# A change to a kernel

A Trainium2 kernel in raw Bass. Each change is traced through the code before it is run; then its result is given, and at the end why.

## The inputs

From the reference program:

~~~python
kernel_name = 'mk_adj_preln_d2_adj_256_de66d6'
_drawn_inputs = setup_inputs
def setup_inputs(seed: int = 0):
    np.random.seed(seed)
    _w = jnp.asarray
    def _rec_inputs():
        import jax
        import jax.numpy as jnp
        _gk = jax.random.key(seed)
        x = -0.0005146 + 1 * jax.random.normal(jax.random.fold_in(_gk, 1), (8, 2048, 256), jnp.float32)
        _w = (1.0 + jnp.arange(2048, dtype=jnp.float32)) ** -0.5
        _w = _w / _w.mean()
        _pij = jnp.clip(0.015625 * _w[:, None] * _w[None, :], 0.0, 1.0)
        _a = jax.random.uniform(jax.random.fold_in(_gk, 2), (8, 2048, 2048)) < _pij
        adj = _a.astype(jnp.int32)
        return x, adj
    x, adj = _rec_inputs()
    def _L0_gnn_setup():
        import jax, jax.numpy as jnp
        import numpy as np
        B, N, C, OUT, S = (4, 2048, 256, 256, 25)
        DENSITY = 0.008
        key = jax.random.key(seed)
        kA, kX, kW = jax.random.split(key, 3)
        A = jax.random.bernoulli(kA, DENSITY, (B, N, N)).astype(jnp.int32)
        X = jax.random.normal(kX, (B, N, C), dtype=jnp.float32)
        W = jax.random.normal(kW, (2 * C, OUT), dtype=jnp.float32) * np.float32(1.0 / np.sqrt(2 * C))
        b = jnp.zeros((OUT,), dtype=jnp.float32)
        return {'A': A, 'X': X, 'W': W, 'b': b}
    _L0_gnn_all = _L0_gnn_setup()
    _L0_gnn_in = {k: v for k, v in _L0_gnn_all.items() if k in ('W', 'b', )}
    del _L0_gnn_all
    def _L1_gnn_setup():
        import jax, jax.numpy as jnp
        import numpy as np
        NEG_BIG = -9000000000000000.0
        ALPHA = 0.2
        key = jax.random.key(seed)
        k1, k2, k3, k4 = jax.random.split(key, 4)
        B, N, Fin, Fout = (8, 2048, 256, 256)
        h = jax.random.normal(k1, (B, N, Fin), dtype=jnp.float32)
        adj = jax.random.randint(k2, (B, N, N), 0, 2, dtype=jnp.int32)
        limW = 1.414 * np.sqrt(6.0 / (Fin + Fout))
        W = jax.random.uniform(k3, (Fin, Fout), jnp.float32, -limW, limW)
        lima = 1.414 * np.sqrt(6.0 / (2 * Fout + 1))
        a = jax.random.uniform(k4, (2 * Fout, 1), jnp.float32, -lima, lima)
        return {'h': h, 'adj': adj, 'W': W, 'a': a}
    _L1_gnn_all = _L1_gnn_setup()
    _L1_gnn_in = {k: v for k, v in _L1_gnn_all.items() if k in ('W', 'a', )}
    del _L1_gnn_all
    return {
        "x": x,
        "adj": adj,
        "L0_gnn_W": _L0_gnn_in["W"],
        "L0_gnn_b": _L0_gnn_in["b"],
        "L1_gnn_W": _L1_gnn_in["W"],
        "L1_gnn_a": _L1_gnn_in["a"],
    }
def setup_inputs(seed=0):
    import zlib
    import numpy as np
    out = dict(_drawn_inputs(seed))
    spreads = {'L0_gnn_b': (0.0, 0.1)}
    factors = {}
    for name, (base, spread) in spreads.items():
        noise = np.random.default_rng([zlib.crc32(name.encode()), seed]).standard_normal(out[name].shape)
        drawn = base * np.exp(spread * noise) if base else spread * noise
        out[name] = jnp.asarray(drawn.astype(out[name].dtype))
    for name, factor in factors.items():
        out[name] = (out[name] * factor).astype(out[name].dtype)
    return out
~~~

## The kernel

This version passes the check below. Lines that stand in the diff are not repeated here, as marked.

~~~python
from contextlib import ExitStack
import concourse.bass as bass
from concourse import mybir
P = 128
GRAPHS, NODES, CH = 8, 2048, 256
PICKS = 25
TILES_PER_GRAPH = NODES // P
TILES = GRAPHS * TILES_PER_GRAPH
TABLE_ROWS = NODES + 1
TABLE_GRAPHS = 3
ZERO_RUN = (TABLE_GRAPHS - 1) * TABLE_ROWS * CH // P
ROUNDS = (PICKS + 7) // 8
# ... lines 13 to 21 stand in the diff
CHUNKS = NODES // 512
PHASES = [
# ... lines 24 to 35 stand in the diff
        if end - first == 2:
            body(first, 0, even)
            body(first + 1, 1, odd)
            continue
        with eng.Fori(0, (end - first) // 2) as pair:
            body(pair * 2 + first, 0, even)
            body(pair * 2 + (first + 1), 1, odd)
def wait(eng, sem, count):
    if not isinstance(count, int) or count > 0:
        eng.wait_ge(sem, count)
def hold(eng, sem, count):
    eng.wait_ge(sem, count)
    eng.nop(nofuse=True)
def in_slot(tile, slot):
    return (tile - slot) // 2 + 1
def graph_layers(nc, x, adj, w0, b0, w1, a1, out):
    fp32, bf16 = mybir.dt.float32, mybir.dt.bfloat16
    i32, u32 = mybir.dt.int32, mybir.dt.uint32
    ALU = mybir.AluOpType
    ACT = mybir.ActivationFunctionType
    AX = mybir.AxisListType
    x_rows = x.rearrange("g n c -> (g n) c")
    adj_rows = adj.rearrange("g n m -> (g n) m")
    out_rows = out.rearrange("g n c -> (g n) c")
    table = nc.dram_tensor("table", [TABLE_GRAPHS * TABLE_ROWS, CH], fp32, kind="Internal").ap()
    x1_rows = nc.dram_tensor("x1_rows", [GRAPHS * NODES, CH], fp32, kind="Internal").ap()
    def tile_rows(rows, tile):
        return rows[bass.ds(tile * P, P), :]
    def table_tile(tile):
        graph_slot = tile // TILES_PER_GRAPH % TABLE_GRAPHS
        return table[bass.ds(graph_slot * TABLE_ROWS + tile % TILES_PER_GRAPH * P, P), :]
    with ExitStack() as ctx:
        def sb(name, shape, dt=fp32):
            return ctx.enter_context(nc.sbuf_tensor(name, shape, dt))
        def ps(name, shape, dt=fp32):
            return ctx.enter_context(nc.psum_tensor(name, shape, dt))
        def sem(name):
            return ctx.enter_context(nc.semaphore(name))
        def sem2(name):
            return [sem(f"{name}{i}") for i in range(2)]
        ident = sb("ident", [P, P])
        ident_b = sb("ident_b", [P, P], bf16)
        ones = sb("ones", [P, P])
        byte_w = sb("byte_w", [P, P // GROUP], bf16)
        group_base = sb("group_base", [P, GROUPS])
        group_bits = sb("group_bits", [P, TOP, GROUP], i32)
        group_off = sb("group_off", [P, TOP, GROUP], i32)
        table_base = sb("table_base", [P, 9])
        w0_sb = sb("w0_sb", [P, 4, CH])
        b0_sb = sb("b0_sb", [1, CH])
        w1s = sb("w1s", [P, 2, CH + 1])
        wa = sb("wa", [P, 4])
        w2_bc = sb("w2_bc", [P, 2, P])
        ln_stats = sb("ln_stats", [P, NORM_LEAD, 6])
        ln_mv = sb("ln_mv", [P, NORM_LEAD, 2])
        ln_var = sb("ln_var", [P, NORM_LEAD])
        ln_root = sb("ln_root", [P, NORM_LEAD])
        ln_err = sb("ln_err", [P, NORM_LEAD])
        ln_scale = sb("ln_scale", [P, 2, 2])
        ln_shift = sb("ln_shift", [P, 2, 2])
        first_scale = sb("first_scale", [P, NORM_LEAD])
        first_shift = sb("first_shift", [P, NORM_LEAD])
        x_norm = sb("x_norm", [P, 2, CH])
        h_out = sb("h_out", [P, 2, CH])
        adj_pick = sb("adj_pick", [P, NODES], i32)
        is_nbr = sb("is_nbr", [P, NODES], bf16)
        is_nbr_t = sb("is_nbr_t", [P, TILES_PER_GRAPH, P], bf16)
        group_val = sb("group_val", [P, 2, GROUPS])
        top_val = sb("top_val", [P, TOP])
        top_int = sb("top_int", [P, TOP], i32)
        top_col = sb("top_col", [P, TOP], i32)
        nbr_bits = sb("nbr_bits", [P, TOP, GROUP], i32)
        col_keys = sb("col_keys", [P, TOP, GROUP])
        keys = sb("keys", [P, 2, TOP * GROUP])
        top_keys = sb("top_keys", [P, TOP])
        picks = sb("picks", [P, 2, PICKS], u32)
        rows = sb("rows", [P, 2, PICKS * CH])
        x_upd = sb("x_upd", [P, 2, CH])
        h_upd = sb("h_upd", [P, 2, CH])
        agg = sb("agg", [P, CH])
        ha_t = sb("ha_t", [P, 4, P])
        x1 = sb("x1", [P, 2, CH])
        h2 = sb("h2", [P, CH])
        h2_t = sb("h2_t", [P, 2, P])
        wh = sb("wh", [P, 2 * TILES_PER_GRAPH, CH + 1])
        s1 = sb("s1", [P, 2 * TILES_PER_GRAPH])
        s2 = sb("s2", [P, 2 * NODES])
        adj_att = sb("adj_att", [P, NODES], i32)
# ... lines 124 to 130 stand in the diff
        prob_t = sb("prob_t", [P, CHUNKS, 4, P])
        inv_sum = sb("inv_sum", [P, 1])
        x1_att = sb("x1_att", [P, 2, CH])
        result = sb("result", [P, 2, CH])
        zeros = wh[:].rearrange("p t c -> p (t c)")[:, 0:ZERO_RUN]
        first_x = rows[:, 0, 0:NORM_LEAD * CH].rearrange("p (t c) -> p t c", c=CH)
        first_h = rows[:, 1, 0:NORM_LEAD * CH].rearrange("p (t c) -> p t c", c=CH)
        a_bc, a_prod = e[:, 0, 0:2 * CH], e[:, 0, 2 * CH:3 * CH]
        ident_zero = e[:, 1, 0:P]
        group_base_i = adj_pick[:, 0:GROUPS]
        table_base_i = adj_pick[:, GROUPS:GROUPS + 9]
        update_ps = ps("update_ps", [P, 512])
        y_ps, wh_ps, s2_ps = update_ps[:, 0:CH], update_ps[:, 0:CH + 1], update_ps[:, CH + 128:CH + 256]
        nbr_ps = [ps(f"nbr_ps{i}", [P, 8, P], bf16) for i in range(2)]
        byte_ps = ps("byte_ps", [P, 512])
        pt_ps = [ps(f"pt_ps{i}", [P, 4, P]) for i in range(2)]
        att_ps = ps("att_ps", [P, 512])
        weights_loaded, x_first_loaded = sem("weights_loaded"), [sem(f"x_first_loaded{i}") for i in range(3)]
        pool_made, dve_consts_made, wa_made = sem("pool_made"), sem("dve_consts_made"), sem("wa_made")
        ident_made, first_shift_made = sem("ident_made"), sem("first_shift_made")
        zeros_made, zero_stored = sem("zeros_made"), sem("zero_stored")
        x_norm_loaded, adj_pick_loaded, x_upd_loaded = sem2("x_norm_loaded"), sem("adj_pick_loaded"), sem2("x_upd_loaded")
        h_upd_loaded, adj_att_loaded, x1_att_loaded = sem2("h_upd_loaded"), sem("adj_att_loaded"), sem2("x1_att_loaded")
        rows_loaded = sem2("rows_loaded")
        h_stored, x1_stored, result_stored = sem2("h_stored"), sem2("x1_stored"), sem2("result_stored")
        dve_done = sem("dve_done")
        ln_shift_made, h_made = sem("ln_shift_made"), sem("h_made")
        nbr_made, nbr_ps_made, nbr_t_made, byte_made = sem("nbr_made"), sem("nbr_ps_made"), sem("nbr_t_made"), sem("byte_made")
        vals_made, picks_made = sem("vals_made"), sem("picks_made")
        agg_made, ha_ps_made, ha_t_made, y_made = sem("agg_made"), sem("ha_ps_made"), sem("ha_t_made"), sem("y_made")
        x1_made, h2_made, h2_ps_made, h2_t_made = sem("x1_made"), sem("h2_made"), sem("h2_ps_made"), sem("h2_t_made")
        wh_ps_made, s2_made = sem("wh_ps_made"), sem("s2_made")
        s2_cur_made, mask_made, masked_made = sem("s2_cur_made"), sem("mask_made"), sem("masked_made")
        pre_made, neg_max_made, prob_made = sem("pre_made"), sem("neg_max_made"), sem("prob_made")
        pt_ps_made, pt_made, att_made = sem("pt_ps_made"), sem("pt_made"), sem("att_made")
        result_made = sem("result_made")
        block = ctx.enter_context(nc.Block())
        @block.sync
        def _(sp):
            third = NORM_LEAD // 3
            for i, loaded in enumerate(x_first_loaded):
                sp.dma_start(first_x[:, i * third:(i + 1) * third, :],
                             x_rows[i * third * P:(i + 1) * third * P, :].rearrange("(t p) c -> p t c", p=P)
                             ).then_inc(loaded, 16)
            sp.dma_start(w1s[:, :, 0:CH], w1.rearrange("(k p) o -> p k o", p=P)).then_inc(weights_loaded, 16)
            sp.dma_start(a_bc, a1.rearrange("n a -> a n").broadcast_to([P, 2 * CH])).then_inc(weights_loaded, 16)
            sp.dma_start(w0_sb[:], w0.rearrange("(k p) o -> p k o", p=P)).then_inc(weights_loaded, 16)
            sp.dma_start(b0_sb[:], b0.rearrange("(a n) -> a n", a=1)).then_inc(weights_loaded, 16)
            sp.wait_ge(zeros_made, 1)
            sp.dma_start(table[NODES:TABLE_ROWS, :], zeros[0:1, 0:CH]).then_inc(zero_stored, 16)
            others = table[TABLE_ROWS:TABLE_GRAPHS * TABLE_ROWS, :].rearrange("r c -> (r c)")
            sp.dma_start(others.rearrange("(p f) -> p f", p=P), zeros).then_inc(zero_stored, 16)
            def step(k, slot, stages):
                nrm, upd, att = k + NORM_LEAD, k - UPDATE_LAG, k - ATTEND_LAG
                if "p" in stages:
                    if isinstance(k, int) and k == 0:
                        sp.wait_ge(dve_consts_made, 2)
                    wait(sp, nbr_made, k)
                    sp.dma_start(adj_pick[:], tile_rows(adj_rows, k)).then_inc(adj_pick_loaded, 16)
                if "a" in stages:
                    wait(sp, mask_made, att)
                    sp.dma_start(adj_att[:], tile_rows(adj_rows, att)).then_inc(adj_att_loaded, 16)
                if "u" in stages:
                    wait(sp, x1_made, upd - 1)
                    sp.dma_start(x_upd[:, slot, :], tile_rows(x_rows, upd)).then_inc(x_upd_loaded[slot], 16)
                    wait(sp, ha_ps_made, upd - 1)
                    wait(sp, h_stored[slot], in_slot(upd, slot) * 16)
                    sp.dma_start(h_upd[:, slot, :], table_tile(upd)).then_inc(h_upd_loaded[slot], 16)
                if "a" in stages:
                    wait(sp, result_made, att - 1)
                    wait(sp, x1_stored[slot], in_slot(att, slot) * 16)
                    sp.dma_start(x1_att[:, slot, :], tile_rows(x1_rows, att)).then_inc(x1_att_loaded[slot], 16)
                if "n" in stages:
                    wait(sp, h_made, nrm - 1)
                    sp.dma_start(x_norm[:, slot, :], tile_rows(x_rows, nrm)).then_inc(x_norm_loaded[slot], 16)
            run_steps(sp, step)
            for stored in (*h_stored, *x1_stored, *result_stored):
                sp.wait_ge(stored, TILES // 2 * 16)
            sp.wait_ge(zero_stored, 32)
        @block.gpsimd
        def _(pool):
            pool.memset(ident_zero, 0.0).then_inc(pool_made, 1)
            pool.memset(ones[:], 1.0).then_inc(pool_made, 1)
            pool.memset(byte_w[:], 0.0).then_inc(pool_made, 1)
            pool.iota(group_base_i, [[-GROUPS, GROUPS]], base=GROUPS * GROUPS, channel_multiplier=0).then_inc(pool_made, 1)
            pool.iota(table_base_i, [[0, 3], [TABLE_ROWS, TABLE_GRAPHS]], base=NODES,
                      channel_multiplier=0).then_inc(pool_made, 1)
            pool.iota(group_off[:], [[0, TOP], [1, GROUP]], base=0, channel_multiplier=0).then_inc(pool_made, 1)
            for o in range(GROUP):
                pool.memset(group_bits[:, :, o:o + 1], 1 << (GROUP - 1 - o)).then_inc(pool_made, 1)
            pool.wait_ge(pool_made, 14)
            pool.affine_select(out=ident[:], in_=ident_zero, compare_op=ALU.not_equal, fill=1.0, base=0,
                               pattern=[[-1, P]], channel_multiplier=1).then_inc(pool_made, 1)
            for o in range(GROUP):
                pool.affine_select(out=byte_w[:], in_=byte_w[:], compare_op=ALU.not_equal,
                                   fill=float(1 << (GROUP - 1 - o)), base=-o,
                                   pattern=[[-GROUP, P // GROUP]], channel_multiplier=1).then_inc(pool_made, 1)
                pool.wait_ge(pool_made, 16 + o)
            pool.wait_ge(zero_stored, 32)
            def step(k, slot, stages):
                if "p" in stages:
                    graph = k // TILES_PER_GRAPH
                    for stored in h_stored:
                        pool.wait_ge(stored, (graph + 1) * (TILES_PER_GRAPH // 2 * 16))
                    if isinstance(k, int) and k == 1:
                        for stored in h_stored:
                            pool.wait_ge(stored, NORM_LEAD // 2 * 16)
                    wait(pool, agg_made, k - 1)
                    hold(pool, picks_made, k + 1)
                    for i in range(PICKS):
                        pool.indirect_dma_start(
                            out=rows[:, slot, i * CH:(i + 1) * CH], out_offset=None, in_=table,
                            in_offset=bass.IndirectOffsetOnAxis(ap=picks[:, slot, i:i + 1], axis=0),
                        ).then_inc(rows_loaded[slot], 16)
# ... lines 245 to 283 stand in the diff
            dve.tensor_copy(group_base[:], group_base_i).then_inc(dve_consts_made, 1)
            dve.tensor_copy(table_base[:], table_base_i).then_inc(dve_consts_made, 1)
            dve.tensor_copy(ident_b[:], ident[:]).then_inc(dve_consts_made, 1)
            dve.wait_ge(weights_loaded, 64)
# ... lines 288 to 295 stand in the diff
                                  ALU.mult).then_inc(dve_consts_made, 1)
# ... lines 297 to 389 stand in the diff
            act.wait_ge(first_shift_made, 1)
            for tile in range(NORM_LEAD):
                act.activation(first_h[:, tile, :], first_x[:, tile, :], ACT.Relu, bias=first_shift[:, tile:tile + 1],
                               scale=first_scale[:, tile:tile + 1]).then_inc(h_made, 1)
                if tile == TILES_PER_GRAPH:
                    act.wait_ge(zero_stored, 32)
                    for stored in h_stored:
                        act.wait_ge(stored, TILES_PER_GRAPH // 2 * 16)
# ... lines 398 to 404 stand in the diff
                        if half == 0:
# ... lines 406 to 439 stand in the diff
                    act.activation(h2[:], x1[:, slot, :], ACT.Relu, bias=ln_shift[:, slot, 1:2],
                                   scale=ln_scale[:, slot, 1:2]).then_inc(h2_made, 1)
                    act.dma_start(tile_rows(x1_rows, upd), x1[:, slot, :]).then_inc(x1_stored[slot], 16)
                    act.wait_ge(h2_ps_made, upd + 1)
                    wait(act, wh_ps_made, upd)
                    act.activation(h2_t[:].rearrange("p j n -> p (j n)"), update_ps[:, 0:2 * P],
                                   ACT.Copy).then_inc(h2_t_made, 1)
                if "n" in stages:
                    act.wait_ge(ln_shift_made, k + 1)
                    wait(act, h_stored[slot], (in_slot(nrm, slot) - 1) * 16)
                    act.activation(h_out[:, slot, :], x_norm[:, slot, :], ACT.Relu, bias=ln_shift[:, slot, 0:1],
                                   scale=ln_scale[:, slot, 0:1]).then_inc(h_made, 1)
                    act.wait_ge(h_made, nrm + 1)
                    act.dma_start(table_tile(nrm), h_out[:, slot, :]).then_inc(h_stored[slot], 16)
                if "u" in stages:
                    place = upd % (2 * TILES_PER_GRAPH)
                    act.wait_ge(wh_ps_made, upd + 1)
                    act.activation(wh[:, bass.ds(place, 1), 0:CH], wh_ps[:, 0:CH], ACT.Copy)
                    act.activation(s1[:, bass.ds(place, 1)], wh_ps[:, CH:CH + 1], ACT.Copy)
                    act.activation(s2[:, bass.ds(place * P, P)], s2_ps, ACT.Copy).then_inc(s2_made, 1)
            run_steps(act, step)
        @block.tensor
        def _(pe):
            pe.wait_ge(pool_made, 23)
# ... lines 464 to 470 stand in the diff
                        wait(pe, nbr_t_made, (k - 1) * 2 + half + 1)
                        for j in range(8):
                            col = (8 * half + j) * P
                            last = pe.transpose(nbr_ps[half][:, j, :], is_nbr[:, col:col + P], ident_b[:])
                        last.then_inc(nbr_ps_made, 1)
                    wait(pe, vals_made, k)
                    pe.wait_ge(nbr_t_made, k * 2 + 2)
                    width = P // GROUP
                    for j in range(TILES_PER_GRAPH):
# ... lines 480 to 485 stand in the diff
                    pe.wait_ge(agg_made, upd + 1)
                    for j in range(4):
                        half = (h_upd[:, slot, :] if j < 2 else agg[:])[:, j % 2 * P:(j % 2 + 1) * P]
                        last = pe.transpose(update_ps[:, j * P:(j + 1) * P], half, ident[:])
                    last.then_inc(ha_ps_made, 1)
                    pe.wait_ge(ha_t_made, upd + 1)
# ... lines 492 to 521 stand in the diff
                    for j in range(2):
                        last = pe.transpose(update_ps[:, j * P:(j + 1) * P], h2[:, j * P:(j + 1) * P], ident[:])
                    last.then_inc(h2_ps_made, 1)
                    pe.wait_ge(h2_t_made, upd + 1)
                    for j in range(2):
                        pe.matmul(wh_ps, h2_t[:, j, :], w1s[:, j, :], start=j == 0, stop=j == 1)
                    for j in range(2):
                        last = pe.matmul(s2_ps, w2_bc[:, j, :], h2_t[:, j, :], start=j == 0, stop=j == 1)
                    last.then_inc(wh_ps_made, 1)
            run_steps(pe, step)
_INS = ["x", "adj", "L0_gnn_W", "L0_gnn_b", "L1_gnn_W", "L1_gnn_a"]
def kernel(**inputs):
    import numpy as np
    import concourse.bacc as bacc
    from concourse.bass_utils import run_bass_kernel_spmd
    nc = bacc.Bacc("TRN2", target_bir_lowering=False, num_devices=1)
    arrays, args = {}, []
    for name in _INS:
        array = np.ascontiguousarray(inputs[name])
        arrays[name] = array
        args.append(nc.dram_tensor(name, array.shape, mybir.dt.from_np(array.dtype), kind="ExternalInput").ap())
    out = nc.dram_tensor("out", (GRAPHS, NODES, CH), mybir.dt.float32, kind="ExternalOutput").ap()
    graph_layers(nc, *args, out)
    ran = run_bass_kernel_spmd(nc, [arrays], core_ids=[0])
    return ran.results[0]["out"]
~~~

## The check

Each version is built for the chip and then run in the instruction-level simulator with its race detector on. The run must end, and the outputs must be finite and agree with the reference within bounds. A version can fail by a data race, a semaphore race, a deadlock, NaN or inf, wrong values, a read of memory that it has not written, or a refusal by the build. The simulator fills memory that was never written with NaN and refuses most reads of bytes that still belong to an earlier tile.

## Change 1, to the kernel above

~~~diff
--- before.py
+++ after.py
@@ -13,9 +13,12 @@
 GROUP = 8
 GROUPS = NODES // GROUP
 TOP = 8 * ROUNDS
-NORM_LEAD, UPDATE_LAG, ATTEND_LAG, RESULT_LAG = 18, 2, 18, 19
+NORM_LEAD, UPDATE_LAG, ATTEND_LAG, MULTIPLY_LAG, RESULT_LAG = 18, 2, 18, 19, 20
 LN_EPS = 1e-5
 NEWTON_STEPS = 3
+ROOT_PARTS = 2 + 3 * NEWTON_STEPS
+NORM_PARTS = ROOT_PARTS + 3
+KEY_PARTS = 5 + 2 * ROUNDS
 ROOT_GUESS = 0x5F3759DF
 LEAKY_SLOPE = 0.2
 NEG_BIG = -9e15
@@ -24,12 +27,14 @@
     (0, 2, "np", "np"),
     (2, 4, "npu", "npu"),
     (4, 18, "npu", "npu"),
-    (18, 20, "npua", "npuar"),
-    (20, 110, "npuar", "npuar"),
-    (110, 128, "puar", "puar"),
-    (128, 130, "uar", "uar"),
-    (130, 146, "ar", "ar"),
-    (146, 148, "r", ""),
+    (18, 20, "npuca", "npucam"),
+    (20, 22, "npucamr", "npucamr"),
+    (22, 110, "npucamr", "npucamr"),
+    (110, 128, "pucamr", "pucamr"),
+    (128, 130, "ucamr", "ucamr"),
+    (130, 132, "camr", "amr"),
+    (132, 146, "amr", "amr"),
+    (146, 148, "mr", "r"),
 ]
 def run_steps(eng, body):
     for first, end, even, odd in PHASES:
@@ -124,7 +129,6 @@
         off_mask = sb("off_mask", [P, NODES], bf16)
         s2_cur = sb("s2_cur", [P, NODES])
         row_max = sb("row_max", [P, 1])
-        s1_cur = sb("s1_cur", [P, 2])
         e = sb("e", [P, 2, NODES])
         neg_pre = sb("neg_pre", [P, 1])
         neg_max = sb("neg_max", [P, 2])
@@ -245,39 +249,41 @@
             run_steps(pool, step)
         @block.vector
         def _(dve):
-            done = [0]
-            def own(instruction):
+            dones = [0]
+            def done(instruction):
                 instruction.then_inc(dve_done, 1)
-                done[0] += 1
-                dve.wait_ge(dve_done, done[0])
+                dones[0] += 1
+                return dones[0]
+            def after(count):
+                dve.wait_ge(dve_done, count)
             def restart():
+                after(dones[0])
                 dve.sem_clear(dve_done)
-                done[0] = 0
-            def largest(top, values):
-                for n in range(ROUNDS):
-                    eight = top[:, 8 * n:8 * n + 8]
-                    own(dve.max(eight, values[:, n % 2, :]))
-                    if n < ROUNDS - 1:
-                        own(dve.match_replace(values[:, 1 - n % 2, :], eight, values[:, n % 2, :], 0.0))
-            def norm_scale(scale, columns):
+                dones[0] = 0
+            def norm_root(part, scale, columns):
                 var, root, err = ln_var[:, columns], ln_root[:, columns], ln_err[:, columns]
-                own(dve.tensor_scalar(var, ln_mv[:, columns, 1], LN_EPS, None, ALU.add))
-                own(dve.tensor_scalar(root.bitcast(i32), var.bitcast(i32), -0.5, float(ROOT_GUESS), ALU.mult, ALU.add))
-                for i in range(NEWTON_STEPS):
-                    own(dve.tensor_tensor(err, root, root, ALU.mult))
-                    own(dve.scalar_tensor_tensor(err, err, -0.5, var, ALU.mult, ALU.mult))
-                    own(dve.scalar_tensor_tensor(scale if i == NEWTON_STEPS - 1 else root, err, 1.5, root,
-                                                 ALU.add, ALU.mult))
+                if part == 0:
+                    return dve.tensor_scalar(var, ln_mv[:, columns, 1], LN_EPS, None, ALU.add)
+                if part == 1:
+                    return dve.tensor_scalar(root.bitcast(i32), var.bitcast(i32), -0.5, float(ROOT_GUESS),
+                                             ALU.mult, ALU.add)
+                if part % 3 == 2:
+                    return dve.tensor_tensor(err, root, root, ALU.mult)
+                if part % 3 == 0:
+                    return dve.scalar_tensor_tensor(err, err, -0.5, var, ALU.mult, ALU.mult)
+                return dve.scalar_tensor_tensor(scale if part == ROOT_PARTS - 1 else root, err, 1.5, root,
+                                                ALU.add, ALU.mult)
             dve.memset(zeros, 0.0).then_inc(zeros_made, 1)
             for tile in range(NORM_LEAD):
                 if tile % (NORM_LEAD // 3) == 0:
                     dve.wait_ge(x_first_loaded[tile // (NORM_LEAD // 3)], 16)
                 last = dve.bn_stats(ln_stats[:, tile, :], first_x[:, tile, :])
-            own(last)
+            after(done(last))
             for tile in range(NORM_LEAD):
                 last = dve.bn_aggr(ln_mv[:, tile, :], ln_stats[:, tile, :])
-            own(last)
-            norm_scale(first_scale[:], slice(0, NORM_LEAD))
+            after(done(last))
+            for part in range(ROOT_PARTS):
+                after(done(norm_root(part, first_scale[:], slice(0, NORM_LEAD))))
             dve.scalar_tensor_tensor(first_shift[:], ln_mv[:, :, 0], -1.0, first_scale[:], ALU.mult,
                                      ALU.mult).then_inc(first_shift_made, 1)
             dve.wait_ge(pool_made, 23)
@@ -288,8 +294,8 @@
             for half in range(2):
                 for k in range(2):
                     n = 2 * half + k
-                    own(dve.tensor_tensor(a_prod, w1s[:, k, 0:CH], a_bc[:, half * CH:(half + 1) * CH], ALU.mult))
-                    own(dve.tensor_reduce(out=wa[:, n:n + 1], in_=a_prod, axis=AX.X, op=ALU.add))
+                    after(done(dve.tensor_tensor(a_prod, w1s[:, k, 0:CH], a_bc[:, half * CH:(half + 1) * CH], ALU.mult)))
+                    after(done(dve.tensor_reduce(out=wa[:, n:n + 1], in_=a_prod, axis=AX.X, op=ALU.add)))
             for k in range(2):
                 dve.tensor_copy(w1s[:, k, CH:CH + 1], wa[:, k:k + 1]).then_inc(dve_consts_made, 1)
                 dve.tensor_scalar(w2_bc[:, k, :], ones[:], wa[:, 2 + k:3 + k], None,
@@ -297,93 +303,141 @@
             dve.wait_ge(zero_stored, 32)
             dve.memset(wh[:, :, CH:CH + 1], 1.0).then_inc(dve_consts_made, 1)
             dve.wait_ge(dve_consts_made, 8)
+            restart()
             def step(k, slot, stages):
                 nrm, upd, att, res = k + NORM_LEAD, k - UPDATE_LAG, k - ATTEND_LAG, k - RESULT_LAG
-                restart()
                 if "p" in stages:
                     wait(dve, nbr_ps_made, k * 2)
                     dve.wait_ge(adj_pick_loaded, (k + 1) * 16)
                     dve.tensor_scalar(is_nbr[:], adj_pick[:], 0, None, ALU.not_equal).then_inc(nbr_made, 1)
+                if "r" in stages:
+                    dve.wait_ge(att_made, res + 1)
+                    inv = done(dve.reciprocal(inv_sum[:], att_ps[:, CH:CH + 1]))
                 if "a" in stages:
                     dve.wait_ge(adj_att_loaded, (att + 1) * 16)
                     dve.tensor_scalar(off_mask[:], adj_att[:], 0, NEG_BIG, ALU.is_le,
                                       ALU.mult).then_inc(mask_made, 1)
+                if "r" in stages:
+                    dve.wait_ge(x1_att_loaded[slot], in_slot(res, slot) * 16)
+                    wait(dve, result_stored[slot], (in_slot(res, slot) - 1) * 16)
+                    after(inv)
+                    dve.scalar_tensor_tensor(result[:, slot, :], att_ps[:, 0:CH], inv_sum[:], x1_att[:, slot, :],
+                                             ALU.mult, ALU.add).then_inc(result_made, 1)
+                def maximum(part):
+                    quarter = slice(part * CH // 4, (part + 1) * CH // 4)
+                    return dve.tensor_reduce(
+                        out=agg[:, quarter], in_=rows[:, slot, :].rearrange("p (k c) -> p c k", c=CH)[:, quarter, :],
+                        axis=AX.X, op=ALU.max)
+                if "u" in stages:
+                    dve.wait_ge(rows_loaded[slot], in_slot(upd, slot) * (PICKS * 16))
+                    wait(dve, ha_ps_made, upd)
+                    maximum(0)
+                    maximum(1)
+                if "p" in stages:
+                    dve.wait_ge(byte_made, k + 1)
+                    based = done(dve.scalar_tensor_tensor(group_val[:, 1, :], byte_ps[:, 0:GROUPS], 0.0, group_base[:],
+                                                          ALU.is_gt, ALU.mult))
+                if "u" in stages:
+                    maximum(2)
+                if "p" in stages:
+                    after(based)
+                    dve.tensor_tensor(group_val[:, 0, :], group_val[:, 1, :], byte_ps[:, 0:GROUPS],
+                                      ALU.add).then_inc(vals_made, 1)
+                if "u" in stages:
+                    maximum(3).then_inc(agg_made, 1)
+                if "a" in stages:
                     dve.wait_ge(mask_made, att + 1)
                     wait(dve, pt_ps_made, (att - 1) * CHUNKS)
-                    hold(dve, s2_cur_made, att + 1)
+                    if "c" in stages:
+                        dve.wait_ge(s2_cur_made, att + 1)
+                    dve.nop(nofuse=True)
                     dve.tensor_tensor_reduce(out=e[:, slot, :], in0=s2_cur[:], in1=off_mask[:], scale=1.0,
                                              scalar=-3.0e38, op0=ALU.add, op1=ALU.max,
                                              accum_out=row_max[:]).then_inc(masked_made, 1)
-                if "u" in stages:
-                    dve.wait_ge(rows_loaded[slot], in_slot(upd, slot) * (PICKS * 16))
-                    wait(dve, ha_ps_made, upd)
-                    dve.tensor_reduce(out=agg[:], in_=rows[:, slot, :].rearrange("p (k c) -> p c k", c=CH),
-                                      axis=AX.X, op=ALU.max).then_inc(agg_made, 1)
-                if "r" in stages:
-                    dve.wait_ge(att_made, res + 1)
-                    own(dve.reciprocal(inv_sum[:], att_ps[:, CH:CH + 1]))
-                    dve.wait_ge(x1_att_loaded[1 - slot], in_slot(res, 1 - slot) * 16)
-                    wait(dve, result_stored[1 - slot], (in_slot(res, 1 - slot) - 1) * 16)
-                    dve.scalar_tensor_tensor(result[:, 1 - slot, :], att_ps[:, 0:CH], inv_sum[:],
-                                             x1_att[:, 1 - slot, :], ALU.mult, ALU.add).then_inc(result_made, 1)
+                if "p" in stages:
+                    hold(dve, vals_made, k + 1)
+                    for n in range(ROUNDS):
+                        eight = top_val[:, 8 * n:8 * n + 8]
+                        now, then = group_val[:, n % 2, :], group_val[:, 1 - n % 2, :]
+                        grouped = done(dve.max(eight, now))
+                        if n < ROUNDS - 1:
+                            after(grouped)
+                            after(done(dve.match_replace(then, eight, now, 0.0)))
                 if "a" in stages:
                     dve.wait_ge(masked_made, att + 1)
+                    pre = done(dve.tensor_scalar(neg_pre[:], row_max[:], s1[:, bass.ds(att % (2 * TILES_PER_GRAPH), 1)],
+                                                 -1.0, ALU.add, ALU.mult))
                     dve.wait_ge(pre_made, att + 1)
-                    own(dve.tensor_scalar(neg_pre[:], row_max[:], s1_cur[:, slot:slot + 1], -1.0, ALU.add, ALU.mult))
                     dve.scalar_tensor_tensor(e[:, slot, :], e[:, slot, :], LEAKY_SLOPE, e[:, slot, :], ALU.mult, ALU.max)
                     wait(dve, prob_made, att - 1)
+                    after(pre)
                     dve.scalar_tensor_tensor(neg_max[:, slot:slot + 1], neg_pre[:], LEAKY_SLOPE, neg_pre[:], ALU.mult,
                                              ALU.min).then_inc(neg_max_made, 1)
-                if "p" in stages:
-                    dve.wait_ge(byte_made, k + 1)
-                    own(dve.scalar_tensor_tensor(group_val[:, 1, :], byte_ps[:, 0:GROUPS], 0.0, group_base[:],
-                                                 ALU.is_gt, ALU.mult))
-                    dve.tensor_tensor(group_val[:, 0, :], group_val[:, 1, :], byte_ps[:, 0:GROUPS],
-                                      ALU.add).then_inc(vals_made, 1)
-                    hold(dve, vals_made, k + 1)
-                    largest(top_val, group_val)
+                if "n" in stages:
+                    dve.wait_ge(x_norm_loaded[slot], in_slot(nrm - NORM_LEAD, slot) * 16)
+                    stats = done(dve.bn_stats(ln_stats[:, 0, :], x_norm[:, slot, :]))
+                    wait(dve, h_made, nrm - 1)
                 if "u" in stages:
                     dve.wait_ge(y_made, upd + 1)
                     dve.wait_ge(x_upd_loaded[slot], in_slot(upd, slot) * 16)
                     wait(dve, x1_stored[slot], (in_slot(upd, slot) - 1) * 16)
                     dve.scalar_tensor_tensor(x1[:, slot, :], y_ps, 0.0, x_upd[:, slot, :], ALU.max,
                                              ALU.add).then_inc(x1_made, 1)
-                if "n" in stages or "u" in stages:
-                    if "n" in stages:
-                        dve.wait_ge(x_norm_loaded[slot], in_slot(nrm - NORM_LEAD, slot) * 16)
-                        last = dve.bn_stats(ln_stats[:, 0, :], x_norm[:, slot, :])
-                    if "u" in stages:
+                    wait(dve, h2_made, upd - 1)
+                c = slice(0 if "n" in stages else 1, 2 if "u" in stages else 1)
+                last_norm = last_key = 0
+                def norm_part(part):
+                    if part == 0:
+                        if "u" not in stages:
+                            return stats
                         dve.wait_ge(x1_made, upd + 1)
-                        last = dve.bn_stats(ln_stats[:, 1, :], x1[:, slot, :])
-                    own(last)
-                    if "n" in stages:
-                        last = dve.bn_aggr(ln_mv[:, 0, :], ln_stats[:, 0, :])
-                    if "u" in stages:
-                        last = dve.bn_aggr(ln_mv[:, 1, :], ln_stats[:, 1, :])
-                    own(last)
-                    if "n" in stages:
-                        wait(dve, h_made, nrm - 1)
-                    if "u" in stages:
-                        wait(dve, h2_made, upd - 1)
-                    c = slice(0 if "n" in stages else 1, 2 if "u" in stages else 1)
-                    norm_scale(ln_scale[:, slot, c], c)
+                        return done(dve.bn_stats(ln_stats[:, 1, :], x1[:, slot, :]))
+                    after(last_norm)
+                    if part == 1:
+                        if "n" in stages:
+                            last = dve.bn_aggr(ln_mv[:, 0, :], ln_stats[:, 0, :])
+                        if "u" in stages:
+                            last = dve.bn_aggr(ln_mv[:, 1, :], ln_stats[:, 1, :])
+                        return done(last)
+                    if part < NORM_PARTS - 1:
+                        return done(norm_root(part - 2, ln_scale[:, slot, c], c))
                     dve.scalar_tensor_tensor(ln_shift[:, slot, c], ln_mv[:, c, 0], -1.0, ln_scale[:, slot, c],
                                              ALU.mult, ALU.mult).then_inc(ln_shift_made, 1)
-                if "p" in stages:
+                def key_part(part):
                     wide = [P, TOP, GROUP]
-                    own(dve.tensor_copy(top_int[:], top_val[:]))
-                    own(dve.tensor_scalar(top_col[:], top_int[:], 8, 3, ALU.logical_shift_right,
-                                          ALU.logical_shift_left))
-                    own(dve.tensor_tensor(nbr_bits[:], top_int[:].unsqueeze(2).broadcast_to(wide), group_bits[:],
-                                          ALU.bitwise_and))
-                    own(dve.tensor_tensor(col_keys[:], top_col[:].unsqueeze(2).broadcast_to(wide), group_off[:],
-                                          ALU.subtract))
-                    own(dve.scalar_tensor_tensor(keys[:, 0, :], nbr_bits[:].rearrange("p t o -> p (t o)"), 0,
-                                                 col_keys[:].rearrange("p t o -> p (t o)"), ALU.not_equal, ALU.mult))
-                    largest(top_keys, keys)
+                    after(last_key)
+                    if part == 0:
+                        return done(dve.tensor_copy(top_int[:], top_val[:]))
+                    if part == 1:
+                        return done(dve.tensor_scalar(top_col[:], top_int[:], 8, 3, ALU.logical_shift_right,
+                                                      ALU.logical_shift_left))
+                    if part == 2:
+                        return done(dve.tensor_tensor(nbr_bits[:], top_int[:].unsqueeze(2).broadcast_to(wide),
+                                                      group_bits[:], ALU.bitwise_and))
+                    if part == 3:
+                        return done(dve.tensor_tensor(col_keys[:], top_col[:].unsqueeze(2).broadcast_to(wide),
+                                                      group_off[:], ALU.subtract))
+                    if part == 4:
+                        return done(dve.scalar_tensor_tensor(
+                            keys[:, 0, :], nbr_bits[:].rearrange("p t o -> p (t o)"), 0,
+                            col_keys[:].rearrange("p t o -> p (t o)"), ALU.not_equal, ALU.mult))
+                    if part < KEY_PARTS - 1:
+                        n = (part - 5) // 2
+                        eight, now, then = top_keys[:, 8 * n:8 * n + 8], keys[:, n % 2, :], keys[:, 1 - n % 2, :]
+                        if part % 2 == 1:
+                            return done(dve.max(eight, now))
+                        return done(dve.match_replace(then, eight, now, 0.0))
                     dve.tensor_scalar(picks[:, slot, :], top_keys[:, 0:PICKS], -1.0,
                                       table_base[:, bass.ds(k // TILES_PER_GRAPH, 1)], ALU.mult,
                                       ALU.add).then_inc(picks_made, 1)
+                if "p" in stages:
+                    last_key = grouped
+                for part in range(max(NORM_PARTS, KEY_PARTS)):
+                    if part < KEY_PARTS and "p" in stages:
+                        last_key = key_part(part)
+                    if part < NORM_PARTS and ("n" in stages or "u" in stages):
+                        last_norm = norm_part(part)
+                restart()
             run_steps(dve, step)
         @block.scalar
         def _(act):
@@ -398,7 +452,8 @@
                 act.wait_ge(h_made, tile + 1)
                 act.dma_start(table_tile(tile), first_h[:, tile, :]).then_inc(h_stored[tile % 2], 16)
             def step(k, slot, stages):
-                nrm, upd, att, res = k + NORM_LEAD, k - UPDATE_LAG, k - ATTEND_LAG, k - RESULT_LAG
+                nrm, upd, att = k + NORM_LEAD, k - UPDATE_LAG, k - ATTEND_LAG
+                mul, res = k - MULTIPLY_LAG, k - RESULT_LAG
                 if "p" in stages:
                     for half in range(2):
                         act.wait_ge(nbr_ps_made, k * 2 + half + 1)
@@ -406,34 +461,41 @@
                             wait(act, byte_made, k)
                         act.activation(is_nbr_t[:, 8 * half:8 * half + 8, :], nbr_ps[half][:],
                                        ACT.Copy).then_inc(nbr_t_made, 1)
-                if "a" in stages:
+                if "c" in stages:
                     graph = att // TILES_PER_GRAPH
                     act.wait_ge(s2_made, (graph + 1) * TILES_PER_GRAPH)
-                    wait(act, neg_max_made, att - 1)
-                    act.activation(s1_cur[:, slot:slot + 1], s1[:, bass.ds(att % (2 * TILES_PER_GRAPH), 1)], ACT.Copy)
                     wait(act, masked_made, att)
                     act.activation(s2_cur[:], s2[:, bass.ds(graph % 2 * NODES, NODES)],
                                    ACT.Copy).then_inc(s2_cur_made, 1)
-                    act.wait_ge(s2_cur_made, att + 1)
+                def copy_chunk(q):
+                    act.wait_ge(pt_ps_made, mul * CHUNKS + q + 1)
+                    if q == 0:
+                        wait(act, att_made, mul)
+                    act.activation(prob_t[:, q, :, :], pt_ps[q % 2][:], ACT.Copy).then_inc(pt_made, 1)
+                def add_s1():
                     act.wait_ge(masked_made, att + 1)
                     act.activation(e[:, slot, :], e[:, slot, :], ACT.Identity,
-                                   bias=s1_cur[:, slot:slot + 1]).then_inc(pre_made, 1)
+                                   bias=s1[:, bass.ds(att % (2 * TILES_PER_GRAPH), 1)]).then_inc(pre_made, 1)
+                if "r" in stages:
+                    act.wait_ge(result_made, res + 1)
+                    act.dma_start(tile_rows(out_rows, res), result[:, slot, :]).then_inc(result_stored[slot], 16)
+                if "u" not in stages and "a" in stages:
+                    add_s1()
+                if "m" in stages:
+                    for q in range(CHUNKS - 1):
+                        copy_chunk(q)
                 if "u" in stages:
                     act.wait_ge(ha_ps_made, upd + 1)
                     wait(act, y_made, upd)
                     act.activation(ha_t[:].rearrange("p j n -> p (j n)"), update_ps[:], ACT.Copy).then_inc(ha_t_made, 1)
-                if "r" in stages:
-                    act.wait_ge(result_made, res + 1)
-                    act.dma_start(tile_rows(out_rows, res), result[:, 1 - slot, :]).then_inc(result_stored[1 - slot], 16)
+                    if "a" in stages:
+                        add_s1()
+                if "m" in stages:
+                    copy_chunk(CHUNKS - 1)
                 if "a" in stages:
                     act.wait_ge(neg_max_made, att + 1)
                     act.activation(e[:, slot, :], e[:, slot, :], ACT.Exp,
                                    bias=neg_max[:, slot:slot + 1]).then_inc(prob_made, 1)
-                    for q in range(CHUNKS):
-                        act.wait_ge(pt_ps_made, att * CHUNKS + q + 1)
-                        if q == 0:
-                            wait(act, att_made, att)
-                        act.activation(prob_t[:, q, :, :], pt_ps[q % 2][:], ACT.Copy).then_inc(pt_made, 1)
                 if "u" in stages:
                     act.wait_ge(ln_shift_made, k + 1)
                     wait(act, h2_ps_made, upd)
@@ -464,7 +526,7 @@
             pe.wait_ge(weights_loaded, 64)
             pe.wait_ge(dve_consts_made, 8)
             def step(k, slot, stages):
-                upd, att = k - UPDATE_LAG, k - ATTEND_LAG
+                upd, mul = k - UPDATE_LAG, k - MULTIPLY_LAG
                 if "p" in stages:
                     pe.wait_ge(nbr_made, k + 1)
                     for half in range(2):
@@ -480,6 +542,28 @@
                         last = pe.matmul(byte_ps[:, j * width:(j + 1) * width], is_nbr_t[:, j, :], byte_w[:],
                                          start=True, stop=True)
                     last.then_inc(byte_made, 1)
+                def transpose_chunk(q):
+                    wait(pe, pt_made, mul * CHUNKS + q - 1)
+                    for j in range(4):
+                        col = (4 * q + j) * P
+                        last = pe.transpose(pt_ps[q % 2][:, j, :], e[:, 1 - slot, col:col + P], ident[:])
+                    last.then_inc(pt_ps_made, 1)
+                def multiply_chunk(q):
+                    pe.wait_ge(pt_made, mul * CHUNKS + q + 1)
+                    for j in range(4):
+                        node_tile = 4 * q + j
+                        place = mul // TILES_PER_GRAPH % 2 * TILES_PER_GRAPH + node_tile
+                        last = pe.matmul(att_ps[:, 0:CH + 1], prob_t[:, q, j, :], wh[:, bass.ds(place, 1), :],
+                                         start=node_tile == 0, stop=node_tile == TILES_PER_GRAPH - 1)
+                    if q == CHUNKS - 1:
+                        last.then_inc(att_made, 1)
+                if "m" in stages:
+                    pe.wait_ge(prob_made, mul + 1)
+                    transpose_chunk(0)
+                    wait(pe, result_made, mul)
+                    for q in range(1, CHUNKS - 1):
+                        transpose_chunk(q)
+                        multiply_chunk(q - 1)
                 if "u" in stages:
                     wait(pe, s2_made, upd)
                     pe.wait_ge(h_upd_loaded[slot], in_slot(upd, slot) * 16)
@@ -492,30 +576,9 @@
                     for j in range(4):
                         pe.matmul(y_ps, ha_t[:, j, :], w0_sb[:, j, :], start=j == 0, stop=False)
                     pe.matmul(y_ps, ones[0:1, :], b0_sb[:], start=False, stop=True).then_inc(y_made, 1)
-                def transpose_chunk(q):
-                    chunk = att * CHUNKS + q
-                    wait(pe, pt_made, chunk - 1)
-                    for j in range(4):
-                        col = (4 * q + j) * P
-                        last = pe.transpose(pt_ps[q % 2][:, j, :], e[:, slot, col:col + P], ident[:])
-                    last.then_inc(pt_ps_made, 1)
-                def multiply_chunk(q):
-                    pe.wait_ge(pt_made, att * CHUNKS + q + 1)
-                    for j in range(4):
-                        node_tile = 4 * q + j
-                        place = att // TILES_PER_GRAPH % 2 * TILES_PER_GRAPH + node_tile
-                        last = pe.matmul(att_ps[:, 0:CH + 1], prob_t[:, q, j, :], wh[:, bass.ds(place, 1), :],
-                                         start=node_tile == 0, stop=node_tile == TILES_PER_GRAPH - 1)
-                    if q == CHUNKS - 1:
-                        last.then_inc(att_made, 1)
-                if "a" in stages:
-                    pe.wait_ge(prob_made, att + 1)
-                    transpose_chunk(0)
-                    wait(pe, result_made, att)
-                    pe.wait_ge(s2_made, (att // TILES_PER_GRAPH + 1) * TILES_PER_GRAPH)
-                    for q in range(1, CHUNKS):
-                        transpose_chunk(q)
-                        multiply_chunk(q - 1)
+                if "m" in stages:
+                    transpose_chunk(CHUNKS - 1)
+                    multiply_chunk(CHUNKS - 2)
                     multiply_chunk(CHUNKS - 1)
                 if "u" in stages:
                     pe.wait_ge(h2_made, upd + 1)
~~~

### Trace

1. Hunks in order.
- Constants: `MULTIPLY_LAG` 19 is new, `RESULT_LAG` becomes 20, and part counts are added.
- `PHASES`: new letters "c" (copy of s2) and "m" (multiply), with new bounds.
- `s1_cur` is removed.
- DVE: `own` becomes `done`/`after`, `restart` waits and then clears, `norm_root` works by part, and the preamble is adapted.
- DVE step: result first, the maximum over `rows` in quarters, group values, mask add, `neg_pre`, then norm and key chains interleaved.
- ACT: `s2_cur` copy under "c", `add_s1` with bias straight from `s1`, `prob_t` copies one step later, result store on `slot`.
- PE: attention transposes and multiplies move to `mul`, split around "u", read `e[:, 1 - slot]`, and drop a wait on `s2_made`.

2. Phases. att=0 at k=18, mul=0 at k=19, res=0 at k=20. The last values are att=127 at k=145, mul=127 at k=146 ("mr"), res=127 at k=147 ("r"). All 128 tiles pass `a`, `m` and `r`. Each `result_stored` reaches 64*16.

3. Part tables. `ROOT_PARTS`=11, `NORM_PARTS`=14, `KEY_PARTS`=13. Norm: part 0 stats, 1 aggregate, 2..12 root parts 0..10, 13 shift. Root part 10 has 10%3=1 and equals `ROOT_PARTS - 1`, so it writes `scale`. Key: 5 max n=0, 6 replace n=0, 7, 8, 9, 10, 11 max n=3, 12 picks. Both chains return None only at their last part, and neither is called again. `last_norm` and `last_key` are variables of `step`, so the nested functions see the updated counts.

4. Does a wait on an older `dve_done` count still mean what it says? Only DVE increments it, and the Trainium skill's PSUM page calls the VectorE queue strict FIFO, so count n arrives with the nth marked instruction. In "np", part 0 returns `stats`; with "u" it returns the later x1 count, which covers stats too. `last_key = grouped` is the fourth max. Each `restart()` runs `after(dones[0])` before `sem_clear`, and both Fori bodies begin from 0. No increment is outstanding at a clear.

5. Same-engine reads after writes on DVE. The second group value has `after(based)`. The result has `after(inv)`. The max reads group_val after `hold(dve, vals_made, k + 1)`. `neg_pre` reads row_max after `masked_made`, and its reader has `after(pre)`. x1 stats wait on `x1_made`. The norm and key chains share no buffer, and each part begins with `after`.

6. The quarters: CH//4=64, so the input is [P,64,25] and the output 64 columns. Only quarter 3 raises `agg_made`, but 0..2 are earlier on the same in-order engine. Their rewrite of `agg` waits for `ha_ps_made >= upd`, placed before `maximum(0)`. Pool's reuse of rows waits for `agg_made`.

7. The e slots. At k=20, DVE writes e[0] for att=2 after `pt_ps_made >= (att - 1)*4` = 4, i.e. every transpose of mul=0. PE at k=20 reads e[1] for mul=1 after `prob_made >= 2`. At k=34, att=16 needs 60: mul=0..14. Right again. `neg_max[slot]` waits `prob_made >= att-1`, the exp of att-2.

8. wh has two graph halves, and mul now lags upd by 17. At k=34, mul=15 reads places 0..15 while upd=32 writes place 0. Can ACT overwrite too soon? ACT's write follows `act.wait_ge(wh_ps_made, upd + 1)`; PE issues that matmul after `multiply_chunk(CHUNKS - 1)` in the same step. The tensor engine page says matmuls start and complete in program order. The overlap is real but ordered.

9. The removed PE wait on `s2_made`. First read of graph g is at k=16g+19. At k=16g+18 PE has executed `wait(pe, s2_made, upd)` with upd=16g+16, the needed count. For g=7 there is no "u" at k=130, so that wait is absent. Yet at k=131 PE waits `prob_made >= 113`; ACT's exp for att=112 comes after its own `s2_made >= 128` under "c". Covered.

10. "c" ends at k=130, att=112, the first tile of graph 7. Tiles 113..127 reuse the same `s2_cur`, and DVE waited for 113 at k=130. Earlier copies wait `masked_made >= att` before overwriting.

11. s1 read directly by DVE and ACT. Writer: ACT's s1 activation before the one raising `s2_made`. ACT orders through `s2_made` in "c"; DVE through `s2_cur_made`. For att=0 both hold at 16. The place being written is upd%32=(att+16)%32, never the one read; reuse 32 tiles later follows `neg_max_made`. A runtime-offset pointer scalar already exists in `table_base[:, bass.ds(...)]` on DVE. For ACT's bias the Trainium skill allows a per-partition pointer operand but does not say how a register-held offset is built; this leaves a little doubt.

12. prob_t and PSUM. ACT copies chunk 0 after `att_made >= mul`. pt_ps reuse waits `pt_made >= mul*4+q-1`: mul=1, q=0 needs 3, so chunk 2 of tile 0 was copied from bank 0. att_ps is written after `result_made >= mul`, and the reciprocal and result of res=mul-1 precede that. update_ps keeps its chain ha_ps, ha_t, y, h2, wh_ps, s2. byte_ps waits `vals_made`.

13. Deadlock at a full step. DVE: is_nbr, then reciprocal (PE's previous step), mask, result, maxima, byte values (PE "p"). PE: chunks 0..2 need ACT copies 0 and 1; multiplies 0, 1 need copies 0, 1. ACT before those waits only for `masked_made >= att`, and result (DVE early). PE then needs agg; ACT copies ha_t, then `add_s1` needs `masked_made`, which needs only s2_cur and last step's transposes. PE produces y and transpose 3 (needs copy 1), ACT copy 3 follows, then exp on `neg_max_made`, whose `pre_made` is given. PE multiplies 2, 3, then h2 after x1 and norm. No cycle. Without "u", add_s1 comes first and needs nothing from "m".

14. SP's x1_att load waits `result_made >= att-1`, which is res=att-2 of the same step. DVE reaches it using only adj_pick, adj_att and earlier loads, and SP issued adj_pick and adj_att first. For k=145: 126 needed, res=125 delivers it. DVE's early `h_made >= nrm-1` is from ACT's step k-2. First trips: k=20 gives `(in_slot-1)*16`=0, skipped as an int; the loop from 22 has only positive counts.

15. Weighing: no fault is found. The riskiest new access is the write of wh place 0 at k=34 beside mul=15's reads, closed by `act.wait_ge(wh_ps_made, upd + 1)`. The remaining doubt is ACT's bias at a register offset. The forecast is that the version passes.

Verdict before the run: it passes the check (chance of passing: 90 in 100).

### Result

The version passed the check.

## Why change 1 passed

A near version deadlocked:

~~~text
DeadlockException: Deadlock detected!
simulate(): machine quiescent with 5 timeline(s) still parked — deadlock:
  Core 0: DVE waits for an instruction of its own.
  The program has branches, so an instruction said to be still to come may never run.
  Core 0: DVE is stuck at I-3318 (ISA, kernel.py:262): dve_done (Sem129) is 35 and must be >= 36. DVE I-3335 (Reciprocal, kernel.py:316) adds 1 on each pass of its loop, and DVE is stuck in that loop at I-3318; 109 more instructions would add to it.
[cut]
~~~

From that version to this one:

~~~diff
--- before.py
+++ after.py
@@ -258,6 +258,5 @@
                 dve.wait_ge(dve_done, count)
             def restart():
-                if dones[0]:
-                    after(dones[0])
+                after(dones[0])
                 dve.sem_clear(dve_done)
                 dones[0] = 0
@@ -305,7 +304,7 @@
             dve.memset(wh[:, :, CH:CH + 1], 1.0).then_inc(dve_consts_made, 1)
             dve.wait_ge(dve_consts_made, 8)
+            restart()
             def step(k, slot, stages):
                 nrm, upd, att, res = k + NORM_LEAD, k - UPDATE_LAG, k - ATTEND_LAG, k - RESULT_LAG
-                restart()
                 if "p" in stages:
                     wait(dve, nbr_ps_made, k * 2)
@@ -439,4 +438,5 @@
                     if part < NORM_PARTS and ("n" in stages or "u" in stages):
                         last_norm = norm_part(part)
+                restart()
             run_steps(dve, step)
         @block.scalar
~~~

The most fragile place is the clear of `dve_done`, since `dones[0]` is a count kept while the code is written out and the semaphore is counted on every loop pass. Here `restart()` stands at the end of `step`, so `after(dones[0])` asks for the increments of that same body, then clears. Every body starts at 0, on the first pass and on the back edge.

The near version called `restart()` at the top of `step`. The number in the wait then came from the body written just before. A "npucamr" step marks 1 + 1 + 7 + 1 + 1 + 13 + 12 = 36 instructions. A "pucamr" step lacks the `x_norm` statistics and marks 35. In the loop over 110 to 128, the first body's wait was written with 36, left by the loop before. The first pass meets it. The second pass follows a "pucamr" body that gave 35, and DVE parks.

The message says just this: `dve_done` "is 35 and must be >= 36", inside the loop that holds the Reciprocal. It does not name the phase; only this loop fits those counts, so the phase is an inference. The other loops follow a body of equal count: 34, 36 and 2. The rule comes from the code and the message.

The trace in hindsight. Step 4 decided it: "both Fori bodies begin from 0" is what the closing `restart()` secures, though the step did not count 36 against 35.

Step 11 is false in "For att=0 both hold at 16": `s2_made` must reach 16, but DVE's wait is `s2_cur_made` at att + 1 = 1. Step 13 is false in "waits only for `masked_made >= att`, and result": ACT also waits for `nbr_ps_made` and, under "c", `s2_made`. The latter needs 16 at k=18, and upd=15 at k=17 supplies it, so no cycle arises.

Step 5 is false in "each part begins with `after`": part 0 of `norm_part` returns before `after(last_norm)`, and with "u" it waits for `x1_made` only. This does no harm, since the waits in front of each restart have already covered the earlier reads of `ln_stats`. Step 13 is also inexact in "chunks 0..2 need ACT copies 0 and 1": of this tile's copies, transpose 2 needs only copy 0, by `mul * CHUNKS + q - 1`, and transposes 0 and 1 need none; copy 1 is needed by `multiply_chunk(1)`. The other recounted numbers hold. The result settles step 11's doubt about ACT's bias at a register offset for the build and simulator only; the chip was not run.

To carry over. When a semaphore is cleared once per body and its wait number is a count kept while the code is written out, count the increments of each body and compare every loop's entry path with its back edge. A wait and clear at the end of the same body does not depend on which body came before.
